# Gated cross-attention layer with feed-forward, using split-precision matmuls

A Trainium2 kernel in raw Bass, and a series of changes to it. Each change is traced through the code, then its result is given.

The kernel runs a Flamingo layer over NB blocks of 128 rows: cross-attention with 16 heads of 32, then a gated feed-forward. Each fp32 operand is split into a float32r high part and a low part, and `mm3` sums three matmuls over them in PSUM. Sync moves blocks between HBM and the double-buffered `xin`, `cin` and `xres`; the tensor engine multiplies and transposes; the scalar and vector engines evacuate the eight PSUM banks; gpsimd does powers, divisions and residual adds. Each engine runs its own `slot` per block, finishing the attention of block b - 1 while block b is projected, with the first and last slots unrolled around a loop of two. Ordering between engines comes from counting semaphores raised on completion, and banks are reused under several names, such as `BTK`, `BO` and `BTP[1]` on bank 6.

## The inputs

The reference program's inputs, by name, type and shape:

~~~text
x: float32 [32, 128, 512]
ctx_2048: float32 [32, 128, 512]
g_xattn: float32 [1]
g_ffn: float32 [1]
L0_xattn_q_w: float32 [512, 512]
L0_xattn_q_b: float32 [512]
L0_xattn_k_w: float32 [512, 512]
L0_xattn_k_b: float32 [512]
L0_xattn_v_w: float32 [512, 512]
L0_xattn_v_b: float32 [512]
L0_xattn_k_img_w: float32 [512, 512]
L0_xattn_k_img_b: float32 [512]
L0_xattn_v_img_w: float32 [512, 512]
L0_xattn_v_img_b: float32 [512]
L0_xattn_o_w: float32 [512, 512]
L0_xattn_o_b: float32 [512]
L0_xattn_norm_q_w: float32 [512]
L0_xattn_norm_k_w: float32 [512]
L0_xattn_norm_k_img_w: float32 [512]
L0_ffn_gate_w: float32 [512, 8]
L0_ffn_up_w: float32 [512, 2048]
L0_ffn_down_w: float32 [2048, 512]
L0_ffn_expert_weight: float32 [512, 512]
L0_ffn_ln_gamma: float32 [512]
L0_ffn_ln_beta: float32 [512]
~~~

## The kernel

This version passes the check below. Parts that the changes do not touch are left out, as marked.

~~~python
from contextlib import ExitStack
import concourse.bass as bass
from concourse import mybir
F32 = mybir.dt.float32
F32R = mybir.dt.float32r
ALU = mybir.AluOpType
ACT = mybir.ActivationFunctionType
AX = mybir.AxisListType
P = 128
D = 512
KT = D // P
NH = 16
HD = D // NH
HG = P // HD
NG = NH // HG
EPS_LN = 1e-5
EPS_RMS = 1e-6
DMA = 16
def flamingo_layer(nc, t, out):
    NB = t["x"].shape[0]
    INTER = t["down"].shape[1] // D * P
    NI = INTER // P
    NE = t["gate"].shape[1] // KT
    GB = D // P
    NGRP = NB // GB
    x2_dram = nc.dram_tensor("x2_scratch", [NB, P, D], F32, kind="Internal").ap()
    def at_least(eng, sem, value, apart=False):
        if isinstance(value, int) and value <= 0:
            return
        eng.wait_ge(sem, value)
        if apart and not isinstance(value, int):
            eng.sem_inc(passed[eng], 1)
    with ExitStack() as whole:
        def sem(name):
            return whole.enter_context(nc.semaphore(name))
        def sb(ctx, name, shape, dt=F32):
            return ctx.enter_context(nc.sbuf_tensor(name, shape, dt))
        wide = whole.enter_context(nc.psum_tensor("wide", [P, NG, D], F32))
        bank = [wide[:, n, :] for n in range(NG)]
        bank += [whole.enter_context(nc.psum_tensor(f"bank{n}", [P, D], F32))[:, :] for n in range(NG, 8)]
# ... lines 41 to 47 left out
        s_pow = sem("powers_set")
        def mm3(eng, dst, stat, mov, first=True, last=True, ready=None):
            n = len(stat)
            for k, ((ah, al), (bh, bl)) in enumerate(zip(stat, mov)):
                if ready:
                    ready(k)
                eng.matmul(dst, ah, bh, start=first and k == 0, stop=False)
                eng.matmul(dst, ah, bl, start=False, stop=False)
                mm = eng.matmul(dst, al, bh, start=False, stop=last and k == n - 1)
            return mm
        WN = ("wk", "wq", "wv", "wo")
        W = {n: (sb(whole, n + "_hi", [P, KT, D], F32R), sb(whole, n + "_lo", [P, KT, D], F32R)) for n in WN}
# ... lines 60 to 65 left out
        with ExitStack() as ctx:
# ... lines 67 to 92 left out
            mk, mq = sb(ctx, "mk", [P, 1]), sb(ctx, "mq", [P, 1])
            rk, rq = sb(ctx, "rk", [P, 1]), sb(ctx, "rq", [P, 1])
            nmx = sb(ctx, "nmx", [P, NH])
            rs = sb(ctx, "rs", [P, NH])
            rr = sb(ctx, "rr", [P, NH])
            w_stage = [prob, fx, fy, fx]
            ld_w = [[sem(f"ld_w{n}{k}") for k in range(KT)] for n in range(4)]
            ld_bk, ld_bq, ld_bv, ld_bo, ld_n = (sem("ld_" + n) for n in ("bk", "bq", "bv", "bo", "norms"))
            ld_x, ld_c, ld_r = ([sem(f"{s}{n}") for n in range(2)] for s in ("ld_x", "ld_c", "ld_r"))
            wh, wl, cst, kdz, kd_in = sem("weights_hi"), sem("weights_lo"), sem("row_consts"), sem("kd_zero"), sem("kd_in")
            pe_K, pe_Q, pe_Tx, pe_TP, pe_PV, pe_Tk, pe_Tq, pe_S, pe_O = (
                sem("pe_" + n) for n in ("K", "Q", "Tx", "TP", "PV", "Tk", "Tq", "S", "O"))
            dv_kb, dv_qb, dv_kf, dv_qf, dv_xT, dv_pT, dv_ah, dv_aT, dv_vb, dv_kT, dv_qT, dv_mx, dv_rr, dv_bs, dv_st, dv_xn = (
                sem("dv_" + n) for n in ("kb", "qb", "kf", "qf", "xT", "pT", "ah", "aT", "vb", "kT", "qT", "mx", "rr", "bs", "st", "xn"))
            ac_sk, ac_sq, ac_xT, ac_pT, ac_aT, ac_v, ac_kT, ac_qT, ac_c, ac_e = (
                sem("ac_" + n) for n in ("sk", "sq", "xT", "pT", "aT", "v", "kT", "qT", "c", "e"))
            po_mk, po_rk, po_mq, po_rq, po_v, po_c, po_r, po_var, po_rs, po_p = (
                sem("po_" + n) for n in ("mk", "rk", "mq", "rq", "v", "c", "r", "var", "rs", "p"))
            BK, BQ, BTK, BTX, BTQ, BV, BO = (bank[n] for n in (4, 7, 6, 7, 4, 5, 6))
            BTP = [bank[n] for n in (5, 6, 4, 5)]
            def has(b):
                return not isinstance(b, int) or 0 <= b < NB
            def ff_pair(b):
                return (b - (NB - 2)) * 2 if isinstance(b, int) and NB - 2 <= b < NB else None
            def is_slot(b, n):
                return isinstance(b, int) and b == n
            def first(b):
                return isinstance(b, int) and b == 0
            def run(eng, slot, before=None):
                if before:
                    before()
                for b in range(3):
                    slot(b, b % 2)
                with eng.Fori(0, (NB - 6) // 2) as i:
                    for j in range(2):
                        slot(i * 2 + (3 + j), (3 + j) % 2)
                for b in range(NB - 3, NB + 1):
                    slot(b, b % 2)
            def parity_count(b, par):
                return (b - par) // 2 * DMA + DMA if isinstance(b, int) else (b - par) * (DMA // 2) + DMA
            def cols(a, k):
                return a[:, k * P:(k + 1) * P]
            def strip(h):
                return slice(h * HD, (h + 1) * HD)
            @block.sync
            def _(sp):
                def weight(n):
                    w = t[WN[n]].rearrange("p (k n) -> p k n", k=KT)
                    for k in range(KT):
                        sp.dma_start(w_stage[n][:, k, :], w[:, k, :]).then_inc(ld_w[n][k], DMA)
                def row(dst, src, s):
                    sp.dma_start(dst[:, :], t[src].broadcast_to([P, D])).then_inc(s, DMA)
                def load(b, par, src, dst, s):
                    sp.dma_start(dst[par][:, :], src[b]).then_inc(s[par], DMA)
                def before():
                    load(0, 0, t["x"], xin, ld_x)
                    sp.dma_start(ident[:, :], t["ident"]).then_inc(s_ident, DMA)
                    load(0, 0, t["ctxT"], cin, ld_c)
                    weight(0)
                    row(bk, "bk", ld_bk)
                    weight(1)
                    row(nqk, "nq", ld_n)
                    row(junk_q, "nk", ld_n)
                    row(bq, "bq", ld_bq)
                    load(1, 1, t["x"], xin, ld_x)
                    weight(2)
                    row(bv, "bv", ld_bv)
                    load(1, 1, t["ctxT"], cin, ld_c)
                def before_second():
                    for n in range(2):
                        sp.dma_start(gains[:, n:n + 1], t[("g_xattn", "g_ffn")[n]].broadcast_to([P, 1])).then_inc(s_gains, DMA)
                    row(tgbo, "bo", ld_bo)
                    sp.wait_ge(wl, 2 * KT)
                    weight(3)
                    sp.wait_ge(dv_xn, 1)
                    load(2, 0, t["x"], xin, ld_x)
                def slot(b, par):
                    if has(b) and has(b + 2):
                        at_least(sp, ac_c, b + 1, apart=True)
                        at_least(sp, po_c, b + 1, apart=True)
                        load(b + 2, par, t["ctxT"], cin, ld_c)
                    if has(b):
                        at_least(sp, dv_x2, b - 1, apart=True)
                        load(b, par, t["x"], xres, ld_r)
                        if first(b):
                            sp.wait_ge(kdz, 2)
                        at_least(sp, ac_kT, b + 1, apart=True)
                        at_least(sp, dv_kT, b + 1, apart=True)
                        for h in range(HG):
                            sp.dma_start(kd[strip(h), :, :, h, :].bitcast(F32), kT[strip(h), :, :, :].bitcast(F32)).then_inc(kd_in, DMA)
                        if first(b):
                            before_second()
                    if has(b) and has(b + 3):
                        at_least(sp, dv_xn, b + 2, apart=True)
                        load(b + 3, 1 - par, t["x"], xin, ld_x)
                    if has(b - 1):
                        at_least(sp, dv_x2, b, apart=True)
                        sp.dma_start(x2_dram[b - 1], x2[1 - par][:, :]).then_inc(st_x2[1 - par], DMA)
                    if is_slot(b, NB - 3):
                        for n in range(2):
                            sp.wait_ge(st_x2[n], GB // 2 * DMA)
                        ff.load_first(sp)
                run(sp, slot, before)
            @block.tensor
            def _(pe):
# ... lines 198 to 200 left out
                def split_weight(b, n):
                    return (lambda k: pe.wait_ge(wl, n * KT + k + 1)) if first(b) else None
                def turn(src, dst, s):
                    for k in range(KT):
                        mm = pe.transpose(cols(dst, k), cols(src, k), ident[:, :])
                    mm.then_inc(s, 1)
                def turn_x(b):
                    if has(b - 1):
                        at_least(pe, dv_qb, b)
                    at_least(pe, dv_xn, b + 1)
                    turn(xn, BTX, pe_Tx)
# ... lines 212 to 224 left out
                def values(a, g):
                    if g == 0:
                        at_least(pe, ac_v, a + 1)
                        at_least(pe, po_v, a + 1)
                    at_least(pe, dv_pT, a * NG + (g + 1))
                    mm = mm3(pe, bank[g], [(cols(v_hi, g), cols(v_lo, g))], [(pT_hi[:, g, :], pT_lo[:, g, :])])
                    if g == NG - 1:
                        mm.then_inc(pe_PV, 1)
                def scores(b):
                    at_least(pe, dv_qT, b + 1)
                    at_least(pe, kd_in, (b + 1) * (HG * DMA))
                    for g in range(NG):
                        mm3(pe, bank[g], [(cols(qT_hi, g), cols(qT_lo, g))],
                            [tuple(kd[:, n, g, :, :].rearrange("p h k -> p (h k)") for n in range(2))]).then_inc(pe_S, 1)
                def before():
                    pe.wait_ge(s_ident, DMA)
                    turn_x(0)
                def slot(b, par):
                    a = b - 1
                    b_last = is_slot(b, NB)
                    if has(b):
                        at_least(pe, po_c, b + 1)
                        at_least(pe, dv_qT, b)
                        mm3(pe, BK, cT, wk, ready=split_weight(b, 0)).then_inc(pe_K, 1)
                    if b_last:
                        ff.turn(pe, 0, 0)
                    if has(a):
                        turn_probs(a, b, 0)
                        turn_probs(a, b, 1)
                    if b_last:
                        ff.turn(pe, 0, 1)
                    if has(b):
                        at_least(pe, dv_xT, b + 1)
                        mm3(pe, BQ, xT, wq, ready=split_weight(b, 1)).then_inc(pe_Q, 1)
                    if has(a):
                        turn_probs(a, b, 2)
                    if has(b):
                        at_least(pe, dv_kf, b + 1)
                        turn(kf, BTK, pe_Tk)
                    if has(a):
                        values(a, 0)
                        turn_probs(a, b, 3)
                        if b_last:
                            ff.turn(pe, 0, 2)
                        values(a, 1)
                        values(a, 2)
                        if b_last:
                            ff.turn(pe, 0, 3)
                    if has(b + 1) and not first(b):
                        turn_x(b + 1)
                    if has(a):
                        values(a, 3)
                    if b_last:
                        pe.wait_ge(dv_pT, a * NG + 3)
                        ff.upward(pe, 0, 0)
                    if has(b):
                        at_least(pe, dv_qf, b + 1)
                        turn(qf, BTQ, pe_Tq)
                        mm3(pe, BV, cT, wv, ready=split_weight(b, 2)).then_inc(pe_V, 1)
                    if has(a):
                        at_least(pe, ac_aT, a + 1)
                    if has(b):
                        scores(b)
                    if first(b):
                        turn_x(1)
                    if has(a):
                        if first(a):
                            pe.wait_ge(wl, 4 * KT)
                        at_least(pe, dv_aT, a + 1)
                        at_least(pe, dv_kT, b + 1 if has(b) else b)
                        mm3(pe, BO, [(aT_hi[:, g, :], aT_lo[:, g, :]) for g in range(NG)], wo).then_inc(pe_O, 1)
                run(pe, slot, before)
            @block.vector
            def _(dve):
                def sub(dst, a, hi):
                    return dve.tensor_tensor(dst, a, hi.bitcast(F32), ALU.subtract)
                def stats(b, par):
                    at_least(dve, ld_x[par], parity_count(b, par))
                    at_least(dve, po_rs, b)
                    dve.bn_stats(st6[:, :], xin[par][:, :]).then_inc(dv_bs, 1)
                    at_least(dve, dv_xn, b)
                    at_least(dve, dv_bs, b + 1, apart=True)
                    dve.bn_aggr(mv[:, :], st6[:, :]).then_inc(dv_st, 1)
                def normalise(b, par):
                    at_least(dve, po_rs, b + 1)
                    at_least(dve, pe_Tx, b)
                    dve.tensor_scalar(xn[:, :], xin[par][:, :], mv[:, 0:1], rstd[:, 0:1], ALU.subtract, ALU.mult).then_inc(dv_xn, 1)
                def lo_xT(b):
                    at_least(dve, ac_xT, b + 1)
                    sub(xnT_lo[:, :], BTX, xnT_hi[:, :]).then_inc(dv_xT, 1)
                def lo_probs(a, g):
                    at_least(dve, ac_pT, a * NG + (g + 1))
                    sub(pT_lo[:, g, :], BTP[g], pT_hi[:, g, :]).then_inc(dv_pT, 1)
                def maxima(b, g):
                    at_least(dve, pe_S, b * NG + (g + 1))
                    at_least(dve, ac_e, b * NG + (g + 1) - NG)
                    dve.tensor_reduce(nmx[:, g * HG:(g + 1) * HG], bank[g].rearrange("p (h k) -> p h k", h=HG),
                                      AX.X, ALU.max, negate=True).then_inc(dv_mx, 1)
                def inverse(b, g):
                    at_least(dve, ac_e, b * NG + (g + 1))
                    at_least(dve, po_p, b * NG + (g + 1) - NG)
                    hs = slice(g * HG, (g + 1) * HG)
                    dve.reciprocal(rr[:, hs], rs[:, hs]).then_inc(dv_rr, 1)
                def weight_lo(n, k):
                    hi, lo = W[WN[n]]
                    dve.wait_ge(wh, n * KT + k + 1)
                    sub(lo[:, k, :], w_stage[n][:, k, :], hi[:, k, :]).then_inc(wl, 1)
                def before():
                    dve.memset(kd[:, 0, :, :, :].bitcast(mybir.dt.uint32), 0).then_inc(kdz, 1)
                    stats(0, 0)
                    normalise(0, 0)
                    weight_lo(0, 0)
                    lo_xT(0)
                    for k in range(1, KT):
                        weight_lo(0, k)
                    for k in range(KT):
                        weight_lo(1, k)
                def slot(b, par):
                    a = b - 1
                    b_last = is_slot(b, NB)
                    if has(b):
                        if first(b):
                            dve.wait_ge(ld_bk, DMA)
                        at_least(dve, pe_K, b + 1)
                        dve.tensor_tensor(kb[:, :], BK, bk[:, :], ALU.add).then_inc(dv_kb, 1)
                    if has(a):
                        inverse(a, 3)
# ... lines 352 to 362 left out
                    if has(b):
# ... lines 364 to 369 left out
                        dve.scalar_tensor_tensor(out=kf[:, :], in0=kb[:, :], scalar=rk[:, 0:1], in1=nqk[:, :],
                                                 op0=ALU.mult, op1=ALU.mult).then_inc(dv_kf, 1)
                        if ff_pair(b - 1) is not None:
                            ff.normalise(dve, 0, ff_pair(b - 1) + 1)
                        at_least(dve, pe_Q, b + 1)
                        dve.tensor_tensor(qb[:, :], BQ, bq[:, :], ALU.add).then_inc(dv_qb, 1)
                    if has(a):
                        if first(a):
                            weight_lo(3, 2)
                        lo_probs(a, 2)
                    if b_last:
                        ff.piece_lo(dve, 0)
                    if has(b):
                        at_least(dve, ac_kT, b + 1)
                        sub(kT[:, 1, :, :], BTK.rearrange("p (g k) -> p g k", g=NG), kT[:, 0, :, :]).then_inc(dv_kT, 1)
                    if has(a):
                        lo_probs(a, 3)
# ... lines 387 to 389 left out
                        ff.lo_T(dve, 0, 2)
                        ff.lo_T(dve, 0, 3)
                    if has(b):
                        at_least(dve, po_rq, b + 1)
                        dve.tensor_scalar(qf[:, :], qb[:, :], rq[:, 0:1], None, ALU.mult).then_inc(dv_qf, 1)
                    if first(b):
                        for k in range(KT):
                            weight_lo(2, k)
                        stats(1, 1)
                    if has(b + 1) and not first(b):
                        lo_xT(b + 1)
                    if has(b):
                        at_least(dve, ac_qT, b + 1)
                        sub(qT_lo[:, :], BTQ, qT_hi[:, :]).then_inc(dv_qT, 1)
                        normalise(1, 1) if first(b) else None
                    if has(a):
                        at_least(dve, ac_aT, a + 1)
                        at_least(dve, pe_O, a)
                        dve.tensor_scalar(aT_hi[:, :, :], aT[:, :, :], 0.0, None, ALU.add).then_inc(dv_ah, 1)
                        at_least(dve, dv_ah, a + 1)
                        sub(aT_lo[:, :, :], aT[:, :, :], aT_hi[:, :, :]).then_inc(dv_aT, 1)
                    if b_last:
                        ff.prepare(dve)
                    if has(b):
# ... lines 414 to 416 left out
                        at_least(dve, po_v, b)
                        dve.tensor_tensor(vb[:, :], BV, bv[:, :], ALU.add).then_inc(dv_vb, 1)
                        if first(b):
                            dve.wait_ge(ld_bo, DMA)
                            dve.wait_ge(s_tanh, 1)
                            dve.tensor_scalar(tgbo[:, :], tgbo[:, :], tanh_g[:, 0:1], None, ALU.mult).then_inc(cst, 1)
                        for g in range(NG):
                            maxima(b, g)
                        inverse(b, 0)
                        lo_xT(1) if first(b) else None
                        if has(b + 2):
                            stats(b + 2, par)
                        if ff_pair(b) is not None:
                            ff.stats(dve, 0, ff_pair(b))
                        inverse(b, 1)
                    if has(a):
# ... lines 433 to 447 left out
            def _(act):
                def copy(dst, src):
                    return act.activation(dst, src, ACT.Copy)
                def hi_xT(b):
                    at_least(act, pe_Tx, b + 1)
                    copy(xnT_hi[:, :], BTX).then_inc(ac_xT, 1)
                def hi_ctx(b, par):
                    at_least(act, ld_c[par], parity_count(b, par))
                    at_least(act, pe_V, b)
                    copy(cT_hi[:, :], cin[par][:, :]).then_inc(ac_c, 1)
                def hi_probs(a, g):
                    at_least(act, pe_TP, a * NG + (g + 1))
                    copy(pT_hi[:, g, :], BTP[g]).then_inc(ac_pT, 1)
                def exps(b, g):
                    at_least(act, dv_mx, b * NG + (g + 1))
                    at_least(act, dv_rr, b * NG + (g + 1) - NG)
                    for h in range(HG):
                        n = g * HG + h
                        i = act.activation(prob[:, g, h * P:(h + 1) * P], cols(bank[g], h), ACT.Exp,
                                           bias=nmx[:, n:n + 1], scale=1.0, accum_out=rs[:, n:n + 1])
                    i.then_inc(ac_e, 1)
                def weight_hi(n, k):
                    act.wait_ge(ld_w[n][k], DMA)
                    copy(W[WN[n]][0][:, k, :], w_stage[n][:, k, :]).then_inc(wh, 1)
                def before():
                    hi_ctx(0, 0)
                    weight_hi(0, 0)
                    hi_xT(0)
                    for k in range(1, KT):
                        weight_hi(0, k)
                    for k in range(KT):
                        weight_hi(1, k)
                def slot(b, par):
# ... lines 481 to 486 left out
                    if has(b):
                        at_least(act, dv_kb, b + 1)
                        at_least(act, po_mk, b)
                        act.activation(junk_k[:, :], kb[:, :], ACT.Square, accum_out=ssk[:, :]).then_inc(ac_sk, 1)
                    if has(a):
                        hi_probs(a, 1)
                        if b_last:
                            ff.hi_T(act, 0, 1)
                        hi_probs(a, 2)
                    if b_last:
                        act.wait_ge(pe_V, NB)
                        ff.piece_hi(act, 0)
                    if has(b):
                        at_least(act, pe_Tk, b + 1)
                        at_least(act, kd_in, b * (HG * DMA))
                        copy(kT[:, 0, :, :], BTK.rearrange("p (g k) -> p g k", g=NG)).then_inc(ac_kT, 1)
                        if first(b):
                            act.wait_ge(cst, 1)
                        at_least(act, dv_qb, b + 1)
                        at_least(act, po_mq, b)
                        act.activation(junk_q[:, :], qb[:, :], ACT.Square, accum_out=ssq[:, :]).then_inc(ac_sq, 1)
                    if first(b):
                        for k in range(KT):
                            weight_hi(2, k)
                    if has(a):
                        hi_probs(a, 3)
                    if b_last:
                        ff.hi_T(act, 0, 2)
                        ff.hi_T(act, 0, 3)
                    if has(b + 1) and not first(b):
                        hi_xT(b + 1)
                    if has(a):
                        at_least(act, pe_PV, a + 1)
                        at_least(act, dv_aT, a)
                    for h in range(HG):
                        if h == 2 and has(b):
                            at_least(act, pe_Tq, b + 1)
                            copy(qT_hi[:, :], BTQ).then_inc(ac_qT, 1)
                        if has(a):
                            i = copy(aT[strip(h), :, :], wide[strip(h), :, h * P:(h + 1) * P])
# ... lines 527 to 534 left out
                    if has(b):
                        for g in range(NG):
                            exps(b, g)
                            if g == 0:
                                at_least(act, dv_vb, b + 1)
                                copy(v_hi[:, :], vb[:, :]).then_inc(ac_v, 1)
                                hi_xT(1) if first(b) else None
                    if first(b):
                        for k in range(KT):
                            weight_hi(3, k)
                run(act, slot, before)
            @block.gpsimd
            def _(pool):
                def power(r, m, got, count, s):
                    at_least(pool, got, count)
                    pool.tensor_tensor(r[:, :], m[:, :], powers[:, 0:1], ALU.pow).then_inc(s, 1)
                def inv_rms(b, ss, m, r, got, s_m, s_r, scale):
                    at_least(pool, got, b + 1, apart=True)
                    pool.tensor_scalar(m[:, :], ss[:, :], scale / D, scale * EPS_RMS, ALU.mult, ALU.add).then_inc(s_m, 1)
                    power(r, m, s_m, b + 1, s_r)
                def lo_ctx(b, par):
                    at_least(pool, ac_c, b + 1)
                    pool.tensor_tensor(cT_lo[:, :], cin[par][:, :], cT_hi[:, :].bitcast(F32), ALU.subtract).then_inc(po_c, 1)
                def inv_std(b):
                    at_least(pool, dv_xn, b)
                    at_least(pool, dv_st, b + 1, apart=True)
                    pool.tensor_scalar(var[:, :], mv[:, 1:2], EPS_LN, None, ALU.add).then_inc(po_var, 1)
                    power(rstd, var, po_var, b + 1, po_rs)
                def divide(b, g):
                    at_least(pool, dv_rr, b * NG + (g + 1))
                    p = prob[:, g, :].rearrange("p (h k) -> p h k", h=HG)
                    r = rr[:, g * HG:(g + 1) * HG].unsqueeze(2).broadcast_to([P, HG, P])
                    pool.tensor_tensor(p, p, r, ALU.mult).then_inc(po_p, 1)
                def before():
                    pool.memset(powers[:, :], -0.5).then_inc(s_pow, 1)
                    pool.memset(kd[:, 1, :, :, :].bitcast(mybir.dt.uint32), 0).then_inc(kdz, 1)
                    pool.wait_ge(s_pow, 1)
                    inv_std(0)
                    lo_ctx(0, 0)
                def slot(b, par):
                    a = b - 1
                    if has(b):
                        inv_rms(b, ssk, mk, rk, ac_sk, po_mk, po_rk, 1.0)
                    if has(a):
                        divide(a, 3)
                    if has(b):
                        inv_rms(b, ssq, mq, rq, ac_sq, po_mq, po_rq, float(HD))
                        if first(b):
                            inv_std(1)
                            lo_ctx(1, 1)
                            pool.wait_ge(cst, 2)
                        at_least(pool, ld_r[par], parity_count(b, par))
                        pool.tensor_tensor(xres[par][:, :], xres[par][:, :], tgbo[:, :], ALU.add).then_inc(po_r, 1)
                        if has(b + 1) and not first(b):
                            lo_ctx(b + 1, 1 - par)
                        at_least(pool, ac_v, b + 1)
                        pool.tensor_tensor(v_lo[:, :], vb[:, :], v_hi[:, :].bitcast(F32), ALU.subtract).then_inc(po_v, 1)
                        divide(b, 0)
                        if has(b + 2):
                            inv_std(b + 2)
                        if ff_pair(b) is not None:
                            ff.inv_std(pool, 0, ff_pair(b))
                        divide(b, 1)
                        divide(b, 2)
                        if ff_pair(b) is not None:
                            ff.inv_std(pool, 0, ff_pair(b) + 1)
# ... lines 601 to 603 left out
def feed_forward_start(nc, whole, t, x2_dram, bank, ident, tanh_g, powers, W, fx, fy, pe_V, at_least, mm3):
    NB = t["x"].shape[0]
    NI = t["down"].shape[1] // D
    NE = t["gate"].shape[1] // KT
    GB = D // P
    def sb(name, shape, dt=F32):
        return whole.enter_context(nc.sbuf_tensor(name, shape, dt))
    def sem(name):
        return whole.enter_context(nc.semaphore(name))
# ... lines 613 to 627 left out
    BG, BTG = bank[6], bank[7]
    BE = [bank[n] for n in (6, 4, 6, 4)]
# ... lines 630 to 640 left out
    def piece(kind, n):
        place[kind, n] = len(pieces)
        tiles = KT if kind == "ex" else NI
        pieces.append((t[kind].rearrange("p (i n) -> p i n", i=tiles)[:, n, :], kind, n))
# ... lines 645 to 649 left out
    def parts(n):
        _, kind, i = pieces[n]
        return (ex_hi[:, i, :], ex_lo[:, i, :]) if kind == "ex" else {"up": up, "down": down}[kind][i]
    def have(kind, n):
        return place[kind, n] + 1
    def load_x(sp, g, j):
        sp.dma_start(xn[j], x2_dram[g * GB + j]).then_inc(ld_x[j], DMA)
    def load_piece(sp, n):
        if n >= nstage:
            sp.wait_ge(fl, n - nstage + 1)
        sp.dma_start(stage[n % nstage], pieces[n][0]).then_inc(ld_s[n % nstage], DMA)
    def load_first(sp):
        for j in range(GB):
            load_x(sp, 0, j)
        for n in range(nstage):
            load_piece(sp, n)
        sp.dma_start(ga_raw[:, :], t["gate"]).then_inc(ld_g, DMA)
        for src, dst in (("gamma", gamma), ("beta", beta)):
            sp.dma_start(dst[:, :], t[src].broadcast_to([P, D])).then_inc(ld_g, DMA)
    def turn(pe, g, j):
        at_least(pe, dv_xn, g * GB + (j + 1))
        if isinstance(g, int) and g == 0:
            dst = bank[7]
            at_least(pe, dv_T, j)
        else:
            dst = bank[7 - j % 2 * 2]
            if j >= 2:
                at_least(pe, dv_T, g * GB + (j - 1))
            elif j == 1:
                at_least(pe, ac_r, g * NI)
        for k in range(KT):
            mm = pe.transpose(dst[:, k * P:(k + 1) * P], xn[j][:, k * P:(k + 1) * P], ident[:, :])
        mm.then_inc(pe_T, 1)
    def turned(g, j):
        b = bank[7] if isinstance(g, int) and g == 0 else bank[7 - j % 2 * 2]
        return b.rearrange("p (k n) -> p k n", k=KT)
    def upward(pe, g, i):
        if isinstance(g, int) and g == 0:
            pe.wait_ge(fl, have("up", i))
        if i == 0:
            at_least(pe, ac_T, g * GB + GB)
# ... lines 691 to 694 left out
        mm3(pe, bank[4 + i % 2], [tuple(w[:, k * P:(k + 1) * P] for w in up[i]) for k in range(KT)],
            [(xT_hi[:, k, :], xT_lo[:, k, :]) for k in range(KT)]).then_inc(pe_U, 1)
    def hi_T(act, g, j):
        at_least(act, pe_T, g * GB + (j + 1))
        act.activation(xT_hi[:, :, j * P:(j + 1) * P], turned(g, j), ACT.Copy).then_inc(ac_T, 1)
    def piece_hi(act, n):
        act.wait_ge(ld_s[n % nstage], (n // nstage + 1) * DMA)
        act.activation(parts(n)[0], stage[n % nstage], ACT.Copy).then_inc(fh, 1)
    def stats(dve, g, j):
        at_least(dve, ld_x[j], g * DMA + DMA)
        dve.bn_stats(st6[:, :], xn[j]).then_inc(dv_bs, 1)
        at_least(dve, po_rs, g * GB + j)
        at_least(dve, dv_xn, g * GB + j)
        at_least(dve, dv_bs, g * GB + (j + 1), apart=True)
        dve.bn_aggr(mv[:, :], st6[:, :]).then_inc(dv_st, 1)
    def normalise(dve, g, j):
        at_least(dve, po_rs, g * GB + (j + 1))
        dve.tensor_scalar(xn[j], xn[j], mv[:, 0:1], rstd[:, 0:1], ALU.subtract, ALU.mult).then_inc(dv_xn, 1)
    def lo_T(dve, g, j):
        c = slice(j * P, (j + 1) * P)
        at_least(dve, ac_T, g * GB + (j + 1))
        dve.tensor_tensor(xT_lo[:, :, c], turned(g, j), xT_hi[:, :, c].bitcast(F32), ALU.subtract).then_inc(dv_T, 1)
    def piece_lo(dve, n):
        hi, lo = parts(n)
        dve.wait_ge(fh, n + 1)
        dve.tensor_tensor(lo, stage[n % nstage], hi.bitcast(F32), ALU.subtract).then_inc(fl, 1)
    def prepare(dve):
        dve.wait_ge(ld_g, 3 * DMA)
        dve.tensor_scalar(gamma[:, :], gamma[:, :], tanh_g[:, 1:2], None, ALU.mult).then_inc(fcst, 1)
        dve.tensor_scalar(beta[:, :], beta[:, :], tanh_g[:, 1:2], None, ALU.mult).then_inc(fcst, 1)
        dve.wait_ge(ga_split, 1)
        dve.tensor_tensor(ga_lo[:, :], ga_raw[:, :], ga_hi[:, :].bitcast(F32), ALU.subtract).then_inc(fcst, 1)
        for n in range(1, nstage):
            piece_lo(dve, n)
        dve.wait_ge(fcst, 2)
    def inv_std(pool, g, j):
        at_least(pool, dv_xn, g * GB + j)
        at_least(pool, dv_st, g * GB + (j + 1), apart=True)
        pool.tensor_scalar(var[:, :], mv[:, 1:2], EPS_LN, None, ALU.add).then_inc(po_var, 1)
        at_least(pool, po_var, g * GB + (j + 1))
        pool.tensor_tensor(rstd[:, :], var[:, :], powers[:, 0:1], ALU.pow).then_inc(po_rs, 1)
    class start:
        pass
    start.GB, start.NB, start.NE, start.NI = (
        GB, NB, NE, NI)
    start.ac_G, start.ac_h, start.ac_m, start.ac_r, start.dv_a, start.dv_h, start.dv_l, start.dv_o = (
        ac_G, ac_h, ac_m, ac_r, dv_a, dv_h, dv_l, dv_o)
    start.dv_s, start.dv_top, start.dv_y, start.dv_yb, start.dv_ys, start.fcst, start.fl, start.ga_split = (
        dv_s, dv_top, dv_y, dv_yb, dv_ys, fcst, fl, ga_split)
    start.ld_g, start.ld_r, start.pe_D, start.pe_E, start.pe_G, start.pe_T, start.pe_TG, start.pe_U = (
        ld_g, ld_r, pe_D, pe_E, pe_G, pe_T, pe_TG, pe_U)
    start.po_r, start.po_ys, start.po_yv, start.st_o = (
        po_r, po_ys, po_yv, st_o)
    start.BE, start.BG, start.BTG, start.beta, start.down, start.ex_hi, start.ex_lo, start.ga_hi = (
        BE, BG, BTG, beta, down, ex_hi, ex_lo, ga_hi)
    start.ga_lo, start.ga_raw, start.gamma, start.hT_hi, start.hT_lo, start.have, start.hi_T, start.hid = (
        ga_lo, ga_raw, gamma, hT_hi, hT_lo, have, hi_T, hid)
    start.inv_std, start.lg, start.lo_T, start.load_first, start.load_piece, start.load_x, start.normalise, start.nstage = (
        inv_std, lg, lo_T, load_first, load_piece, load_x, normalise, nstage)
    start.piece_hi, start.piece_lo, start.pieces, start.place, start.prepare, start.relu, start.stats, start.turn = (
        piece_hi, piece_lo, pieces, place, prepare, relu, stats, turn)
    start.up, start.upward, start.xT_hi, start.xT_lo, start.y = (
        up, upward, xT_hi, xT_lo, y)
    return start
def feed_forward(nc, ctx, block, ff, t, out, x2_dram, bank, ident, tanh_g, powers, dv_x2, st_x2, at_least, mm3):
    NB, NI, NE, GB = ff.NB, ff.NI, ff.NE, ff.GB
    NGRP = NB // GB
    def sb(name, shape, dt=F32):
        return ctx.enter_context(nc.sbuf_tensor(name, shape, dt))
    for name, w in (("up", ff.up), ("down", ff.down)):
# ... lines 765 to 769 left out
    yst6, ymv, yrstd = sb("yst6", [P, GB, 6]), sb("ymv", [P, GB, 2]), sb("yrstd", [P, GB])
    def run(eng, group, before=None, after=None):
        if before:
            before()
        group(0)
        with eng.Fori(1, NGRP - 1) as i:
            group(i)
        group(NGRP - 1)
        if after:
            after()
    def static(g):
        return isinstance(g, int)
    def due(i):
        end = ff.place["up", i + 3] if i + 3 < NI else len(ff.pieces)
        return range(ff.place["up", i + 2], end) if i + 2 < NI else range(0)
    first_new = ff.place["up", KT]
    def freed(eng):
        eng.wait_ge(dv_x2, NB)
        for n in range(2):
            eng.wait_ge(st_x2[n], NB // 2 * DMA)
    @block.sync
    def _(sp):
        def before():
            freed(sp)
            for n in range(GB):
                sp.sem_inc(ff.st_o[n], DMA)
            for n in range(ff.nstage, len(ff.pieces)):
                ff.load_piece(sp, n)
                if n < ff.nstage + GB:
                    next_x(0, n - ff.nstage)
        def next_x(g, j):
            at_least(sp, ff.pe_T, g * GB + (j + 1), apart=True)
            ff.load_x(sp, g + 1, j)
        def group(g):
            first, last = (static(g) and g == n for n in (0, NGRP - 1))
            for j in range(GB):
                if not first and not last:
                    next_x(g, j)
            if not (static(g) and g == 0):
                finish(g - 1)
        def finish(g):
            for j in range(GB):
                at_least(sp, ff.st_o[j], g * DMA + DMA, apart=True)
                sp.dma_start(res[j][:, :], x2_dram[g * GB + j]).then_inc(ff.ld_r[j], DMA)
            for j in range(GB):
                at_least(sp, ff.dv_o, g * GB + (j + 1), apart=True)
                sp.dma_start(out[g * GB + j], res[j][:, :]).then_inc(ff.st_o[j], DMA)
        def after():
            finish(NGRP - 1)
            for j in range(GB):
                sp.wait_ge(ff.st_o[j], (NGRP + 1) * DMA)
        run(sp, group, before, after)
    @block.tensor
    def _(pe):
        def gate(g):
            at_least(pe, ff.ac_m, g * GB - 1)
            mm3(pe, ff.BG[0:NE, :], [(ff.ga_hi[:, k * NE:(k + 1) * NE], ff.ga_lo[:, k * NE:(k + 1) * NE]) for k in range(KT)],
                [(ff.xT_hi[:, k, :], ff.xT_lo[:, k, :]) for k in range(KT)]).then_inc(ff.pe_G, 1)
        def downward(g, i):
            if static(g) and g == 0:
                pe.wait_ge(ff.fl, ff.have("down", i))
            at_least(pe, ff.dv_l, g * NI + (i + 1))
            for j in range(GB):
# ... lines 833 to 879 left out
        def copy(dst, src):
            return act.activation(dst, src, ACT.Copy)
        def before():
            act.wait_ge(ff.ld_g, 3 * DMA)
            copy(ff.ga_hi[:, :], ff.ga_raw[:, :]).then_inc(ff.ga_split, 1)
            for n in range(1, ff.nstage):
                ff.piece_hi(act, n)
# ... lines 887 to 933 left out
        def add(g, j):
            at_least(dve, ff.pe_D, g * NI + NI)
            at_least(dve, ff.ac_m, g * GB + (j + 1))
            dve.tensor_tensor(ff.y[j][:, :], bank[j], ff.y[j][:, :], ALU.add).then_inc(ff.dv_y, 1)
        def y_stats(g, j):
            at_least(dve, ff.dv_y, g * GB + (j + 1))
            dve.bn_stats(yst6[:, j, :], ff.y[j][:, :]).then_inc(ff.dv_yb, 1)
            at_least(dve, ff.dv_yb, g * GB + (j + 1), apart=True)
            dve.bn_aggr(ymv[:, j, :], yst6[:, j, :]).then_inc(ff.dv_ys, 1)
# ... lines 943 to 979 left out
        def scale_y(g, j):
            at_least(pool, ff.dv_ys, g * GB + (j + 1), apart=True)
            pool.tensor_scalar(yvar[:, j:j + 1], ymv[:, j, 1:2], EPS_LN, None, ALU.add).then_inc(ff.po_yv, 1)
            at_least(pool, ff.po_yv, g * GB + (j + 1))
            pool.tensor_tensor(yrstd[:, j:j + 1], yvar[:, j:j + 1], powers[:, 0:1], ALU.pow).then_inc(ff.po_ys, 1)
        def residual(g, j):
            at_least(pool, ff.ld_r[j], g * DMA + DMA)
            pool.tensor_tensor(res[j][:, :], res[j][:, :], ff.beta[:, :], ALU.add).then_inc(ff.po_r, 1)
        def before():
            freed(pool)
            pool.wait_ge(ff.fcst, 3)
# ... lines 991 to 997 left out
        def finish(g):
            for j in range(GB):
                residual(g, j)
                scale_y(g, j)
        def after():
            finish(NGRP - 1)
        run(pool, group, before, after)
def kernel(**inputs):
# ... lines 1006 to 1008 left out
    def f(name):
        return np.asarray(inputs[name])
    def rows_on_partitions(w):
        return np.ascontiguousarray(w.reshape(-1, P, w.shape[1]).transpose(1, 0, 2).reshape(P, -1))
# ... lines 1013 to 1040 left out
    t = {n: nc.dram_tensor("in_" + n, a.shape, mybir.dt.from_np(a.dtype), kind="ExternalInput").ap() for n, a in arrays.items()}
    out = nc.dram_tensor("out_x", arrays["x"].shape, F32, kind="ExternalOutput").ap()
# ... lines 1043 to 1046 left out
~~~

## The check

Each version is built for the chip and then run in the instruction-level simulator with its race detector on. The run must end, and the outputs must be finite and agree with the reference within bounds. A version can fail by a data race (a PSUM bank conflict among them), a semaphore race, a deadlock, NaN or inf, wrong values, a read of memory that it has not written, or a refusal by the build. The simulator fills memory that was never written with NaN and refuses most reads of bytes that still belong to an earlier tile.

## Change 1, to the kernel above

This one passes the check and is taken as given; a later change starts from it.

~~~diff
--- before.py
+++ after.py
@@ -1,4 +1,5 @@
 from contextlib import ExitStack
+from types import SimpleNamespace
 import concourse.bass as bass
 from concourse import mybir
 F32 = mybir.dt.float32
@@ -733,29 +734,7 @@
         pool.tensor_scalar(var[:, :], mv[:, 1:2], EPS_LN, None, ALU.add).then_inc(po_var, 1)
         at_least(pool, po_var, g * GB + (j + 1))
         pool.tensor_tensor(rstd[:, :], var[:, :], powers[:, 0:1], ALU.pow).then_inc(po_rs, 1)
-    class start:
-        pass
-    start.GB, start.NB, start.NE, start.NI = (
-        GB, NB, NE, NI)
-    start.ac_G, start.ac_h, start.ac_m, start.ac_r, start.dv_a, start.dv_h, start.dv_l, start.dv_o = (
-        ac_G, ac_h, ac_m, ac_r, dv_a, dv_h, dv_l, dv_o)
-    start.dv_s, start.dv_top, start.dv_y, start.dv_yb, start.dv_ys, start.fcst, start.fl, start.ga_split = (
-        dv_s, dv_top, dv_y, dv_yb, dv_ys, fcst, fl, ga_split)
-    start.ld_g, start.ld_r, start.pe_D, start.pe_E, start.pe_G, start.pe_T, start.pe_TG, start.pe_U = (
-        ld_g, ld_r, pe_D, pe_E, pe_G, pe_T, pe_TG, pe_U)
-    start.po_r, start.po_ys, start.po_yv, start.st_o = (
-        po_r, po_ys, po_yv, st_o)
-    start.BE, start.BG, start.BTG, start.beta, start.down, start.ex_hi, start.ex_lo, start.ga_hi = (
-        BE, BG, BTG, beta, down, ex_hi, ex_lo, ga_hi)
-    start.ga_lo, start.ga_raw, start.gamma, start.hT_hi, start.hT_lo, start.have, start.hi_T, start.hid = (
-        ga_lo, ga_raw, gamma, hT_hi, hT_lo, have, hi_T, hid)
-    start.inv_std, start.lg, start.lo_T, start.load_first, start.load_piece, start.load_x, start.normalise, start.nstage = (
-        inv_std, lg, lo_T, load_first, load_piece, load_x, normalise, nstage)
-    start.piece_hi, start.piece_lo, start.pieces, start.place, start.prepare, start.relu, start.stats, start.turn = (
-        piece_hi, piece_lo, pieces, place, prepare, relu, stats, turn)
-    start.up, start.upward, start.xT_hi, start.xT_lo, start.y = (
-        up, upward, xT_hi, xT_lo, y)
-    return start
+    return SimpleNamespace(**{n: v for n, v in locals().items() if n not in ("nc", "whole", "piece", "sb", "sem")})
 def feed_forward(nc, ctx, block, ff, t, out, x2_dram, bank, ident, tanh_g, powers, dv_x2, st_x2, at_least, mm3):
     NB, NI, NE, GB = ff.NB, ff.NI, ff.NE, ff.GB
     NGRP = NB // GB
~~~

## Change 2, on top of change 1

~~~diff
--- before.py
+++ after.py
@@ -159,7 +159,6 @@
                     weight(2)
                     row(bv, "bv", ld_bv)
                     load(1, 1, t["ctxT"], cin, ld_c)
-                def before_second():
                     for n in range(2):
                         sp.dma_start(gains[:, n:n + 1], t[("g_xattn", "g_ffn")[n]].broadcast_to([P, 1])).then_inc(s_gains, DMA)
                     row(tgbo, "bo", ld_bo)
@@ -168,6 +167,9 @@
                     sp.wait_ge(dv_xn, 1)
                     load(2, 0, t["x"], xin, ld_x)
                 def slot(b, par):
+                    if has(b) and has(b + 3):
+                        at_least(sp, dv_xn, b + 2, apart=True)
+                        load(b + 3, 1 - par, t["x"], xin, ld_x)
                     if has(b) and has(b + 2):
                         at_least(sp, ac_c, b + 1, apart=True)
                         at_least(sp, po_c, b + 1, apart=True)
@@ -181,11 +183,6 @@
                         at_least(sp, dv_kT, b + 1, apart=True)
                         for h in range(HG):
                             sp.dma_start(kd[strip(h), :, :, h, :].bitcast(F32), kT[strip(h), :, :, :].bitcast(F32)).then_inc(kd_in, DMA)
-                        if first(b):
-                            before_second()
-                    if has(b) and has(b + 3):
-                        at_least(sp, dv_xn, b + 2, apart=True)
-                        load(b + 3, 1 - par, t["x"], xin, ld_x)
                     if has(b - 1):
                         at_least(sp, dv_x2, b, apart=True)
                         sp.dma_start(x2_dram[b - 1], x2[1 - par][:, :]).then_inc(st_x2[1 - par], DMA)
~~~

The change folds `before_second` into the sync engine's `before` and moves the load of block `b + 3` into `xin` to the top of its `slot`. Two things are to be checked: whether `dv_xn` can reach `b + 2` without anything sync issues later in that slot, and whether `weight(3)` writes `fx` only after every read of the weights staged there earlier.

In slot 0 the new wait asks for `dv_xn` at 2, from `normalise(1, 1)`. The vector work ahead of it uses the rows, weights 0 to 2, and blocks 0 and 1, all sent in `before` above its own waits on `wl` and `dv_xn`; `po_rs` at 2 comes from `inv_std(1)`, ahead of gpsimd's `ld_r` wait. `kd_in` for block 0 is wanted by `scores(0)`, behind `turn(qf, BTQ, pe_Tq)`. In a later slot b, `inv_std(b + 1)` ran one slot earlier, and `turn_x(b + 1)`, which waits for the same b + 2, stands ahead of `scores(b)`, while `ld_r` is waited for behind both `inv_rms` calls. Nothing that sync sends later is needed.

`w_stage` puts weights 1 and 3 in `fx`. `sp.wait_ge(wl, 2 * KT)` asks for 8, and `wl` counts four `weight_lo(0, k)` and then four `weight_lo(1, k)`, so at 8 every vector read of weight 1 has finished. Each of them had waited for its `wh` count, so the scalar reads of `fx` are over too, and `weight(3)` writes a free buffer.

Verdict: it passes the check.

Result: the version passed the check.

## Change 3, to the kernel above

~~~diff
--- before.py
+++ after.py
@@ -492,14 +492,16 @@
                         hi_probs(a, 1)
                         if b_last:
                             ff.hi_T(act, 0, 1)
+                    if has(b):
+                        at_least(act, pe_Tk, b + 1)
+                        at_least(act, kd_in, b * (HG * DMA))
+                        copy(kT[:, 0, :, :], BTK.rearrange("p (g k) -> p g k", g=NG)).then_inc(ac_kT, 1)
+                    if has(a):
                         hi_probs(a, 2)
                     if b_last:
                         act.wait_ge(pe_V, NB)
                         ff.piece_hi(act, 0)
                     if has(b):
-                        at_least(act, pe_Tk, b + 1)
-                        at_least(act, kd_in, b * (HG * DMA))
-                        copy(kT[:, 0, :, :], BTK.rearrange("p (g k) -> p g k", g=NG)).then_inc(ac_kT, 1)
                         if first(b):
                             act.wait_ge(cst, 1)
                         at_least(act, dv_qb, b + 1)
~~~

The change moves the scalar engine's copy of `BTK` into `kT[:, 0, :, :]`, with its two waits, ahead of `hi_probs(a, 2)`. Two things are to be checked: whether `pe_Tk` can reach `b + 1` without the increment of `ac_pT` from `hi_probs(a, 2)`, and whether `BTP[2]` keeps its transposed probabilities until the later `hi_probs(a, 2)` and `lo_probs(a, 2)` have read them.

On the tensor queue `turn(kf, BTK, pe_Tk)` follows `turn_probs(a, b, 2)` and a wait for `dv_kf` at b + 1. `hi_probs(a, 2)` itself waits for `pe_TP` at a * NG + 3, which `turn_probs(a, b, 2)` raises, so those transposes cannot depend on it. On the vector queue `kf` stands ahead of `lo_probs(a, 2)`, which asks for `ac_pT` at a * NG + 3; `rk` comes from `ssk`, squared on the scalar engine ahead of the moved copy. The other wait, `kd_in` at 64 * b, is completed by the copies that sync issued in slot b - 1. Both waits are met with `hi_probs(a, 2)` still queued.

`BTP[2]` is bank 4, which the tensor engine next writes in `turn(qf, BTQ, pe_Tq)`. `values(a, 2)`, ahead of that, waits for `dv_pT` at a * NG + 3. That count needs `lo_probs(a, 2)`, which waited for the `ac_pT` step of `hi_probs(a, 2)`, so both reads are over. The moved copy reads bank 6. In the last slot `has(b)` is false and the copy is absent.

Verdict: it passes the check.

Result: the version passed the check.

## Change 4, to the kernel above

~~~diff
--- before.py
+++ after.py
@@ -291,7 +291,7 @@
                         if first(a):
                             pe.wait_ge(wl, 4 * KT)
                         at_least(pe, dv_aT, a + 1)
-                        at_least(pe, dv_kT, b + 1 if has(b) else b)
+                        at_least(pe, dv_pT, a * NG + 3)
                         mm3(pe, BO, [(aT_hi[:, g, :], aT_lo[:, g, :]) for g in range(NG)], wo).then_inc(pe_O, 1)
                 run(pe, slot, before)
             @block.vector
@@ -373,6 +373,8 @@
                             ff.normalise(dve, 0, ff_pair(b - 1) + 1)
                         at_least(dve, pe_Q, b + 1)
                         dve.tensor_tensor(qb[:, :], BQ, bq[:, :], ALU.add).then_inc(dv_qb, 1)
+                        at_least(dve, ac_kT, b + 1)
+                        sub(kT[:, 1, :, :], BTK.rearrange("p (g k) -> p g k", g=NG), kT[:, 0, :, :]).then_inc(dv_kT, 1)
                     if has(a):
                         if first(a):
                             weight_lo(3, 2)
~~~

The change makes the output projection wait on `dv_pT` instead of `dv_kT`, and adds a `kT[:, 1, :, :]` subtraction after `qb` on the vector engine. Two things are to be checked: whether `dv_kT` reaching `b + 1` still means that `kT` is final for the `kd` copies, and whether every read of `BTK` has finished before the matmuls write `BO`.

The added subtraction writes `kT[:, 1, :, :]` behind `qb`, and the one ahead of `lo_probs(a, 3)` stays, so each block runs two, each with `.then_inc(dv_kT, 1)`. Block 0 leaves `dv_kT` at 2, and for block 1 sync asks for b + 1 = 2, so its `kd` copies could start before block 1's low half exists.

The pair itself breaks first. In slot 0 `has(a)` and `b_last` are false, so the two subtractions stand back to back. Both wait for `ac_kT` at 1 and neither for `dv_kT`, so no semaphore puts the second write of `kT[:, 1, :, :]` after the first: a data race. Their values are equal, so on a chip this overlap alone would do no harm, unlike the count.

`BO` and `BTK` share bank 6. The wait for `dv_aT` at a + 1 stays ahead of the matmuls, and its subtraction stands behind both reads of `BTK` on the vector engine's strict FIFO queue, so that place holds.

Verdict: it fails with a data race.

Result: the version failed with a data race.

~~~text
RaceCondition: Single-core race (core 0)
WRITE(kT) without proper synchronization with prior op WRITE(kT) which is DVE instruction #18, but this WRITE is only synchronized with DVE instructions through #16.
Prior Instruction I-1404 : DVE TensorTensor wait:S[ac_kT]>=1 out=[dt.float32r@kT_set+512:[[1024, 128], [1, 512]]] in=[dt.float32@bank6_set:[[512, 128], [1, 512]], dt.float32@kT_set:[[1024, 128], [1, 512]]] op=AluOpType.subtract  update:S[dv_kT]++1
Current Instruction I-1406 : DVE TensorTensor wait:S[ac_kT]>=1 out=[dt.float32r@kT_set+512:[[1024, 128], [1, 512]]] in=[dt.float32@bank6_set:[[512, 128], [1, 512]], dt.float32@kT_set:[[1024, 128], [1, 512]]] op=AluOpType.subtract  update:S[dv_kT]++1
~~~

## Change 5, to the kernel above

~~~diff
--- before.py
+++ after.py
@@ -1,4 +1,5 @@
 from contextlib import ExitStack
+from types import SimpleNamespace
 import concourse.bass as bass
 from concourse import mybir
 F32 = mybir.dt.float32
@@ -158,7 +159,6 @@
                     weight(2)
                     row(bv, "bv", ld_bv)
                     load(1, 1, t["ctxT"], cin, ld_c)
-                def before_second():
                     for n in range(2):
                         sp.dma_start(gains[:, n:n + 1], t[("g_xattn", "g_ffn")[n]].broadcast_to([P, 1])).then_inc(s_gains, DMA)
                     row(tgbo, "bo", ld_bo)
@@ -167,6 +167,9 @@
                     sp.wait_ge(dv_xn, 1)
                     load(2, 0, t["x"], xin, ld_x)
                 def slot(b, par):
+                    if has(b) and has(b + 3):
+                        at_least(sp, dv_xn, b + 2, apart=True)
+                        load(b + 3, 1 - par, t["x"], xin, ld_x)
                     if has(b) and has(b + 2):
                         at_least(sp, ac_c, b + 1, apart=True)
                         at_least(sp, po_c, b + 1, apart=True)
@@ -180,11 +183,6 @@
                         at_least(sp, dv_kT, b + 1, apart=True)
                         for h in range(HG):
                             sp.dma_start(kd[strip(h), :, :, h, :].bitcast(F32), kT[strip(h), :, :, :].bitcast(F32)).then_inc(kd_in, DMA)
-                        if first(b):
-                            before_second()
-                    if has(b) and has(b + 3):
-                        at_least(sp, dv_xn, b + 2, apart=True)
-                        load(b + 3, 1 - par, t["x"], xin, ld_x)
                     if has(b - 1):
                         at_least(sp, dv_x2, b, apart=True)
                         sp.dma_start(x2_dram[b - 1], x2[1 - par][:, :]).then_inc(st_x2[1 - par], DMA)
~~~

The change imports `SimpleNamespace`, runs the body of `before_second` inside the sync engine's `before`, and puts the `xin` load of block `b + 3` first in `slot`. Two things are to be checked: whether the moved waits on `wl` and `dv_xn` are met without any later sync transfer, and whether `fx` and `xin` are overwritten only after their last readers finish.

The waits moved into `before` are `wl` at `2 * KT`, which is 8, and `dv_xn` at 1. The vector engine's `before` raises both: `normalise(0, 0)` gives the 1, and the eight `weight_lo` calls on weights 0 and 1 give the 8. They need block 0, `ident` and the first two `weight` calls, all issued above the waits. At the top of slot 0 `dv_xn` must be 2, from `normalise(1, 1)`; block 1, the rows and weight 2 are sent in `before` too, and that slot's own transfers are waited for behind it, `kd_in` in `scores(0)` and `ld_r` after `inv_std(1)`. In a later slot `turn_x(b + 1)` needs the same b + 2 ahead of `scores(b)`.

`fx` stages weights 1 and 3. At `wl` 8 all four `weight_lo(1, k)` have read it, each after its `wh` step from the scalar copy. `xin[0]` takes block 2 after `dv_xn` 1, and slot b refills block b + 1's buffer after b + 2. `normalise` is that block's last reader, since its `po_rs` wait puts `stats` before it.

Verdict: it passes the check.

Result: the version passed the check.

## Change 6, on top of change 2

~~~diff
--- before.py
+++ after.py
@@ -97,7 +97,7 @@
             rs = sb(ctx, "rs", [P, NH])
             rr = sb(ctx, "rr", [P, NH])
             w_stage = [prob, fx, fy, fx]
-            ld_w = [[sem(f"ld_w{n}{k}") for k in range(KT)] for n in range(4)]
+            ld_w = [sem(f"ld_w{n}") for n in range(4)]
             ld_bk, ld_bq, ld_bv, ld_bo, ld_n = (sem("ld_" + n) for n in ("bk", "bq", "bv", "bo", "norms"))
             ld_x, ld_c, ld_r = ([sem(f"{s}{n}") for n in range(2)] for s in ("ld_x", "ld_c", "ld_r"))
             wh, wl, cst, kdz, kd_in = sem("weights_hi"), sem("weights_lo"), sem("row_consts"), sem("kd_zero"), sem("kd_in")
@@ -140,7 +140,7 @@
                 def weight(n):
                     w = t[WN[n]].rearrange("p (k n) -> p k n", k=KT)
                     for k in range(KT):
-                        sp.dma_start(w_stage[n][:, k, :], w[:, k, :]).then_inc(ld_w[n][k], DMA)
+                        sp.dma_start(w_stage[n][:, k, :], w[:, k, :]).then_inc(ld_w[n], DMA)
                 def row(dst, src, s):
                     sp.dma_start(dst[:, :], t[src].broadcast_to([P, D])).then_inc(s, DMA)
                 def load(b, par, src, dst, s):
@@ -268,7 +268,7 @@
                         values(a, 2)
                         if b_last:
                             ff.turn(pe, 0, 3)
-                    if has(b + 1) and not first(b):
+                    if has(b + 1):
                         turn_x(b + 1)
                     if has(a):
                         values(a, 3)
@@ -283,8 +283,6 @@
                         at_least(pe, ac_aT, a + 1)
                     if has(b):
                         scores(b)
-                    if first(b):
-                        turn_x(1)
                     if has(a):
                         if first(a):
                             pe.wait_ge(wl, 4 * KT)
@@ -391,15 +389,15 @@
                         at_least(dve, po_rq, b + 1)
                         dve.tensor_scalar(qf[:, :], qb[:, :], rq[:, 0:1], None, ALU.mult).then_inc(dv_qf, 1)
                     if first(b):
+                        stats(1, 1)
+                        normalise(1, 1)
                         for k in range(KT):
                             weight_lo(2, k)
-                        stats(1, 1)
-                    if has(b + 1) and not first(b):
+                    if has(b + 1):
                         lo_xT(b + 1)
                     if has(b):
                         at_least(dve, ac_qT, b + 1)
                         sub(qT_lo[:, :], BTQ, qT_hi[:, :]).then_inc(dv_qT, 1)
-                        normalise(1, 1) if first(b) else None
                     if has(a):
                         at_least(dve, ac_aT, a + 1)
                         at_least(dve, pe_O, a)
@@ -421,7 +419,6 @@
                         for g in range(NG):
                             maxima(b, g)
                         inverse(b, 0)
-                        lo_xT(1) if first(b) else None
                         if has(b + 2):
                             stats(b + 2, par)
                         if ff_pair(b) is not None:
@@ -465,7 +462,7 @@
                                            bias=nmx[:, n:n + 1], scale=1.0, accum_out=rs[:, n:n + 1])
                     i.then_inc(ac_e, 1)
                 def weight_hi(n, k):
-                    act.wait_ge(ld_w[n][k], DMA)
+                    act.wait_ge(ld_w[n], (k + 1) * DMA)
                     copy(W[WN[n]][0][:, k, :], w_stage[n][:, k, :]).then_inc(wh, 1)
                 def before():
                     hi_ctx(0, 0)
@@ -511,7 +508,7 @@
                     if b_last:
                         ff.hi_T(act, 0, 2)
                         ff.hi_T(act, 0, 3)
-                    if has(b + 1) and not first(b):
+                    if has(b + 1):
                         hi_xT(b + 1)
                     if has(a):
                         at_least(act, pe_PV, a + 1)
@@ -536,7 +533,6 @@
                             if g == 0:
                                 at_least(act, dv_vb, b + 1)
                                 copy(v_hi[:, :], vb[:, :]).then_inc(ac_v, 1)
-                                hi_xT(1) if first(b) else None
                     if first(b):
                         for k in range(KT):
                             weight_hi(3, k)
~~~

The change gives each weight one `ld_w` semaphore with counted waits, and moves block 1's normalisation, transpose and split earlier in the first slot. Two things are to be checked: whether `ld_w[n]` reaching `(k + 1) * DMA` guarantees that part `k` has landed in `w_stage[n]`, and whether `normalise(1, 1)`, `turn_x(1)`, `hi_xT(1)` and `lo_xT(1)` can all proceed in the new order.

`weight(n)` issues four transfers with no wait between them, and each now adds 16 to the one `ld_w[n]`, 64 in all. `weight_hi(0, 0)`, in the scalar engine's `before`, waits for 16. The Trainium skill's DMA page says that up to 16 engines each add 1 as their own share lands, and that with two DMAs in flight on one semaphore a later one's increments can fill an earlier one's count. Sixteen can be made up of steps from parts 0 to 3 with part 0 incomplete, so the copy of `w_stage[0][:, 0, :]` may read old bytes, on a chip as well. The count names no single transfer: a semaphore race.

Block 1's new order closes without a circle. `normalise(1, 1)` follows `qf` and `stats(1, 1)`, with `po_rs` 2 from `inv_std(1)`. `turn_x(1)` then has `dv_xn` 2 and `dv_qb` 1, `hi_xT(1)` follows `weight_hi(2, k)`, and `lo_xT(1)` follows `ac_xT` 2. `turn(qf, BTQ, pe_Tq)` comes behind `turn_x(1)` and serves `qT_lo`. The wait on `ld_w[0]` decides.

Verdict: it fails with a semaphore race.

Result: the version failed with a semaphore race.

~~~text
SemaphoreRace: Activation (I-2064) waits for semaphore $162 ld_w0 >= 16, which can be met by SP (I-55) (incremented it to 16) and also by SP (I-58) (incremented it to 64): on hardware the wait may pass after either.
~~~
